# A change to a kernel

A Trainium2 kernel in raw Bass. Each change is traced through the code before it is run; then its result is given, and at the end why.

## The inputs

From the reference program:

~~~python
kernel_name = 'mk_xattn_ffn_d1_seqx_r8_5ab14e'
~~~

The reference program's inputs, by name, type and shape:

~~~text
x: float32 [4, 256, 256]
itok_BxS_13_99985: int32 [4, 256]
ctx_2048: float32 [4, 256, 256]
L0_ffn_gate_W_packed: int32 [2048, 128]
L0_ffn_gate_scales: float32 [2048, 8]
L0_ffn_up_W_packed: int32 [2048, 128]
L0_ffn_up_scales: float32 [2048, 8]
L0_ffn_down_W_packed: int32 [256, 1024]
L0_ffn_down_scales: float32 [256, 64]
~~~

## The kernel

This version passes the check below.

~~~python
import concourse.bass as bass
from concourse import mybir
from contextlib import ExitStack
P = 128
TOKENS, D = 1024, 256
TT = TOKENS // P
KT = D // P
CHUNK = 512
CT = CHUNK // P
E = 4
EF = E * 256
QI = E * KT
EI = 2 * QI
PER_EXPERT = 12500 // E
EPS = 1e-5
WARM_UP = 10
N = 2048
NT = N // P
NPAIR = NT // 2
BLOCK = 32
FP4_SHIFT = 64.0
EARLY = 2
LATE = NPAIR - EARLY
H_AT = {5: 2, 6: 3, 14: 4, 15: 5}
W_AT = {7: 0, 8: 1, 12: 2, 13: 3}
STATS_AT = {1: (1, 0), 2: (1, 1), 10: (2, 0), 11: (2, 1)}
NORM_AT = {3: (1, 0), 4: (1, 1), 12: (2, 0), 13: (2, 1)}
MASK_AT = {4: 4, 5: 5, 6: 6, 7: 7}
DECODE_AT = {5: 0, 9: 1}
def xattn_ffn(nc, x, tok, ctx_w, gate_w, gate_s, up_w, up_s, down_w, down_s, out):
    fp32, f32r, bf16 = mybir.dt.float32, mybir.dt.float32r, mybir.dt.bfloat16
    i32, u16, fp8 = mybir.dt.int32, mybir.dt.uint16, mybir.dt.float8e4
    ALU, ACT = mybir.AluOpType, mybir.ActivationFunctionType
    ds = bass.ds
    stack = ExitStack()
    with stack:
        def sb(name, shape, dt):
            return stack.enter_context(nc.sbuf_tensor(name, shape, dt))
        def sem(name):
            return stack.enter_context(nc.semaphore(name))
        x_sb = sb("x_sb", [P, TT, D], fp32)
        pick = sb("pick", [TT, TT, P], bf16)
        ident = sb("ident", [P, P], fp32)
        neg_half = sb("neg_half", [P, TT], fp32)
        zeros = sb("zeros", [P, CHUNK], bf16)
        warm = sb("warm", [1, 2], fp32)
        stats = sb("stats", [P, TT, 6], fp32)
        mean_var = sb("mean_var", [P, TT, 2], fp32)
        var = sb("var", [P, TT], fp32)
        rstd = sb("rstd", [P, TT], fp32)
        ctx_sb = sb("ctx_sb", [P, TT * D], fp32)
        def all_masks(words):
            return words.bitcast(bf16).rearrange("p (j e t) -> p j e t", j=CT, e=E)
        d_pk = sb("d_pk", [P, KT * N // 2], i32)
        words = CT * E * P // 2
        small = d_pk[0:TT, words:]
        tok_sb = small[:, 0:P]
        below = small[:, P:3 * P].bitcast(fp32).rearrange("j (k t) -> j k t", k=2)
        mask_row = small[:, 3 * P:5 * P].bitcast(bf16).rearrange("j (e t) -> j e t", e=E)
        mask = (all_masks(d_pk[:, 0:words]), all_masks(ctx_sb[:, 0:words]))
        outT_sb = ctx_sb[:, 0:KT * CHUNK].rearrange("p (h t) -> p h t", h=KT)
        h_sb = sb("h_sb", [P, CT, D], fp32)
        cT_hi = sb("cT_hi", [P, KT, EF], f32r)
        cT_lo = sb("cT_lo", [P, KT, EF], f32r)
        hT_hi = sb("hT_hi", [P, KT, TOKENS], f32r)
        hT_lo = sb("hT_lo", [P, KT, TOKENS], f32r)
        act_sb = sb("act_sb", [P, 2, CHUNK], fp32)
        prod_sb = sb("prod_sb", [P, 2, CHUNK], fp32)
        prod_hi = sb("prod_hi", [P, 2, CHUNK], f32r)
        prod_lo = sb("prod_lo", [P, 2, CHUNK], f32r)
        gu_pk = sb("gu_pk", [P, 2, NT * 128], i32)
        gu_sc = sb("gu_sc", [P, 2, NPAIR, 16], fp32)
        d_sc = sb("d_sc", [P, KT * N // BLOCK], fp32)
        d_scx = sb("d_scx", [P, KT, 128], fp32)
        code_hi = sb("code_hi", [P, 512], u16)
        code_lh = sb("code_lh", [P, 512], u16)
        code_mag = sb("code_mag", [P, 512], u16)
        code_sgn = sb("code_sgn", [P, 512], u16)
        gu_code = sb("gu_code", [P, 512], u16)
        d_code = sb("d_code", [P, 256], u16)
        gu_nat = sb("gu_nat", [P, 2, 2, D], fp32)
        d_nat = sb("d_nat", [P, KT, 2, P], fp32)
        wgu_hi = sb("wgu_hi", [P, 2, KT, N], f32r)
        wgu_lo = sb("wgu_lo", [P, 2, KT, N], f32r)
        wd_hi = sb("wd_hi", [P, NT * D], f32r)
        wd_lo = sb("wd_lo", [P, NT * D], f32r)
        bank = [stack.enter_context(nc.psum_tensor(f"bank{b}", [P, 512], fp32)) for b in range(8)]
        ps_z = bank[0:2]
        ps_y = (bank[4:6], bank[2:4])
        ps_gate, ps_up, ps_o = (bank[0], bank[2]), (bank[1], bank[3]), bank[4:6]
        ps_h, ps_w = bank[6], bank[7]
        ps_mask = bank[4:6] + bank[2:4] + bank[2:4] * 2
        ps_out = (bank[6], bank[7])
        s_tok = sem("s_tok")
        s_x, s_ctx = [sem("s_x0"), sem("s_x1"), sem("s_x2")], [sem("s_ctx0"), sem("s_ctx1")]
        s_gusc, s_dsc = sem("s_gusc"), sem("s_dsc")
        s_gupk, s_dpk = [sem("s_gupk0"), sem("s_gupk1")], sem("s_dpk")
        s_out = [sem(f"s_out{n}") for n in range(4)]
        warm_ok = sem("warm_ok")
        pick_ok, ident_ok, pow_ok = sem("pick_ok"), sem("ident_ok"), sem("pow_ok")
        scales_ok = sem("scales_ok")
        mask_step, mask_rows = sem("mask_step"), sem("mask_rows")
        mask_ps, mask_ok = sem("mask_ps"), sem("mask_ok")
        ln_step = sem("ln_step")
        var_ready = sem("var_ready")
        rstd_ready = sem("rstd_ready")
        cT_ps, cT_hi_ok, cT_lo_ok = sem("cT_ps"), sem("cT_hi_ok"), sem("cT_lo_ok")
        h_ready = sem("h_ready")
        h_ps, h_hi_ok, h_lo_ok = sem("h_ps"), sem("h_hi_ok"), sem("h_lo_ok")
        z_ready = sem("z_ready")
        silu_ready = sem("silu_ready")
        a_ready = sem("a_ready")
        am_ready = sem("am_ready")
        a_hi_ok, a_lo_ok = sem("a_hi_ok"), sem("a_lo_ok")
        y_done = sem("y_done")
        x1_ready = sem("x1_ready")
        gu_step, d_step = sem("gu_step"), sem("d_step")
        gu_codes, d_codes = sem("gu_codes"), sem("d_codes")
        gu_nat_ok, d_nat_ok = sem("gu_nat_ok"), sem("d_nat_ok")
        w_ps, w_hi_ok, w_lo_ok = sem("w_ps"), sem("w_hi_ok"), sem("w_lo_ok")
        gate_ready, up_ready = sem("gate_ready"), sem("up_ready")
        gelu_ready = sem("gelu_ready")
        inter_ready = sem("inter_ready")
        i_hi_ok, i_lo_ok = sem("i_hi_ok"), sem("i_lo_ok")
        o_ready = sem("o_ready")
        outT_ok = sem("outT_ok")
        out_ps = sem("out_ps")
        res_ready = sem("res_ready")
        def piece_gu_late(t, m):
            return 2 * EARLY + 3 * t + 1 + m
        def piece_d_early(t):
            return 2 * EARLY + 3 * t
        def piece_d_late(t):
            return 2 * EARLY + 2 * LATE + t
        def piece_d(t):
            return piece_d_early(t) if t < LATE else piece_d_late(t)
        def finished(batch, half):
            t0 = CT * (batch % 2)
            return slice(2 * half, 2 * half + 2) if batch == 0 else slice(t0, t0 + CT)
        x_v = x.rearrange("(j p) d -> p j d", p=P)
        out_v = out.rearrange("(j p) d -> p j d", p=P)
        chunk_cols = [slice(c * CHUNK, (c + 1) * CHUNK) for c in range(2)]
        block = stack.enter_context(nc.Block())
        @block.sync
        def _(sp):
            ctx_v = ctx_w.rearrange("(b p) c -> p b c", p=P)
            ctx_blocks = ctx_sb[:, :].rearrange("p (b c) -> p b c", b=TT)
            for half in range(2):
                tiles = slice(2 * half, 2 * half + 2)
                sp.dma_start(x_sb[:, tiles, :], x_v[:, tiles, :]).then_inc(s_x[half], 16)
            sp.dma_start(tok_sb[:, :], tok.rearrange("(j p) -> j p", p=P)).then_inc(s_tok, 16)
            for half in range(2):
                blocks = slice(CT * half, CT * half + CT)
                sp.dma_start(ctx_blocks[:, blocks, :], ctx_v[:, blocks, :]).then_inc(s_ctx[half], 16)
            sp.dma_start(x_sb[:, CT:TT, :], x_v[:, CT:TT, :]).then_inc(s_x[2], 16)
            for m, s in enumerate((gate_s, up_s)):
                sp.dma_start(gu_sc[:, m, :, :],
                             s.rearrange("(p g i) b -> p g (i b)", g=NPAIR, i=2)).then_inc(s_gusc, 16)
            sp.dma_start(d_sc[:, :].rearrange("p (h b) -> p h b", h=KT),
                         down_s.rearrange("(h p) b -> p h b", p=P)).then_inc(s_dsc, 16)
            for part in range(2):
                cols = slice(part * N // 2, (part + 1) * N // 2)
                for m, w in enumerate((gate_w, up_w)):
                    sp.dma_start(gu_pk[:, m, cols],
                                 w.rearrange("(p i) c -> p (i c)", i=NT)[:, cols]).then_inc(s_gupk[part], 16)
            sp.wait_ge(mask_ok, TT)
            sp.wait_ge(am_ready, QI)
            sp.dma_start(d_pk[:, :].rearrange("p (h c) -> p h c", h=KT),
                         down_w.rearrange("(h p) c -> p h c", p=P)).then_inc(s_dpk, 16)
            for n in range(4):
                sp.wait_ge(res_ready, n + 1)
                sp.dma_start(out_v[:, 2 * n:2 * n + 2, :], x_sb[:, 2 * n:2 * n + 2, :]).then_inc(s_out[n], 16)
            for n in range(4):
                sp.wait_ge(s_out[n], 16)
        @block.gpsimd
        def _(pool):
            nc.gpsimd.memset(zeros[:, :], 0.0).then_inc(warm_ok, 1)
            nc.gpsimd.memset(pick[:, :, :], 0.0).then_inc(pick_ok, 1)
            nc.gpsimd.memset(ident[:, :], 0.0).then_inc(ident_ok, 1)
            nc.gpsimd.memset(neg_half[:, :], -0.5).then_inc(pow_ok, 1)
            pool.wait_ge(pick_ok, 1)
            nc.gpsimd.affine_select(out=pick[:, :, :], in_=pick[:, :, :], compare_op=ALU.not_equal, fill=1.0,
                                    base=0, pattern=[[-1, TT], [0, P]], channel_multiplier=1).then_inc(pick_ok, 1)
            pool.wait_ge(ident_ok, 1)
            nc.gpsimd.affine_select(out=ident[:, :], in_=ident[:, :], compare_op=ALU.not_equal, fill=1.0,
                                    base=0, pattern=[[-1, P]], channel_multiplier=1).then_inc(ident_ok, 1)
            pool.wait_ge(pow_ok, 1)
            def inv_std(batch, half=1):
                pool.wait_ge(var_ready, half + 1 if batch == 0 else batch + 2)
                t = finished(batch, half)
                nc.gpsimd.tensor_tensor(rstd[:, t], var[:, t], neg_half[:, t], ALU.pow).then_inc(rstd_ready, 1)
            def masked(n):
                c, e = n // QI, n % QI // KT
                pool.wait_ge(a_ready, n + 1)
                if n % QI == 0:
                    pool.wait_ge(mask_ok, CT * (c + 1))
                item = prod_sb[:, n % 2, :].rearrange("p (j t) -> p j t", j=CT)
                nc.gpsimd.tensor_tensor(item, item, mask[c][:, :, e, :],
                                        ALU.mult).then_inc(am_ready, 1)
            def dequant_gu(g):
                pool.wait_ge(gu_codes, g + 1)
                for m in range(2):
                    nc.gpsimd.tensor_tensor(
                        gu_nat[:, m, :, :].rearrange("p i (b c) -> p (i b) c", c=BLOCK),
                        gu_code[:, 256 * m:256 * (m + 1)].bitcast(fp8).rearrange("p (b c) -> p b c", c=BLOCK),
                        gu_sc[:, m, g, :].unsqueeze(2).to_broadcast([P, 16, BLOCK]),
                        ALU.mult).then_inc(gu_nat_ok, 1)
            def dequant_d(g):
                pool.wait_ge(d_codes, g + 1)
                nc.gpsimd.tensor_tensor(
                    d_nat[:, :, :, :].rearrange("p h i q -> p h q i"),
                    d_code[:, :].bitcast(fp8).rearrange("p (h q i) -> p h q i", h=KT, i=2),
                    d_scx[:, :, :].unsqueeze(3).to_broadcast([P, KT, P, 2]),
                    ALU.mult).then_inc(d_nat_ok, 1)
            def lo_inter(n, u):
                pool.wait_ge(i_hi_ok, n + 1)
                nc.gpsimd.tensor_tensor(prod_lo[:, u, :], prod_sb[:, u, :], prod_hi[:, u, :].bitcast(fp32),
                                        ALU.subtract).then_inc(i_lo_ok, 1)
            inv_std(0, 0)
            inv_std(0, 1)
            masked(0)
            masked(1)
            masked(2)
            inv_std(1)
            pool.wait_ge(s_gusc, 32)
            nc.gpsimd.tensor_scalar(gu_sc[:, :, :, :].rearrange("p m g b -> p (m g b)"),
                                    gu_sc[:, :, :, :].rearrange("p m g b -> p (m g b)"),
                                    FP4_SHIFT, 1.0, ALU.mult, ALU.mult).then_inc(scales_ok, 1)
            pool.wait_ge(s_dsc, 16)
            nc.gpsimd.tensor_scalar(d_scx[:, :, :].rearrange("p h (b s) -> p (h b) s", s=2),
                                    d_sc[:, :].unsqueeze(2).to_broadcast([P, KT * N // BLOCK, 2]),
                                    FP4_SHIFT, 1.0, ALU.mult, ALU.mult).then_inc(scales_ok, 1)
            pool.wait_ge(scales_ok, 2)
            for n in range(3, EI):
                masked(n)
                if n in DECODE_AT:
                    dequant_gu(DECODE_AT[n])
                if n == 11:
                    inv_std(2)
            dequant_d(0)
            for t in range(NPAIR):
                if t < LATE:
                    dequant_gu(t + EARLY)
                lo_inter(2 * t, 0)
                if t + 1 < NPAIR:
                    dequant_d(t + 1)
                lo_inter(2 * t + 1, 1)
                if t == 1:
                    inv_std(3)
            with pool.Fori(NPAIR, 2 * NPAIR) as t:
                for u in range(2):
                    lo_inter(2 * t + u, u)
        def products(psum, terms, first=True, last=True):
            n = 0
            for w_hi, w_lo, m_hi, m_lo in terms:
                for w, m in ((w_hi, m_hi), (w_hi, m_lo), (w_lo, m_hi)):
                    mm = nc.tensor.matmul(psum, w, m, start=first and n == 0,
                                          stop=last and n == 3 * len(terms) - 1, skip_group_check=True)
                    n += 1
            return mm
        @block.tensor
        def _(pe):
            def spread_mask(j):
                if j >= CT:
                    pe.wait_ge(mask_ok, j - 1)
                nc.tensor.matmul(ps_mask[j][:, :], pick[:, j, :], mask_row[:, :, :],
                                 start=True, stop=True).then_inc(mask_ps, 1)
            def transpose_h(piece, psum, taken=None):
                pe.wait_ge(h_ready, CT * (piece // 2 + 1))
                if taken is not None:
                    pe.wait_ge(h_lo_ok, taken)
                for j in range(CT):
                    mm = nc.tensor.transpose(psum[:, j * P:(j + 1) * P],
                                             h_sb[:, j, piece % 2 * P:(piece % 2 + 1) * P], ident[:, :])
                mm.then_inc(h_ps, 1)
            def transpose_gu(g, m, piece):
                if piece:
                    pe.wait_ge(w_lo_ok, piece)
                pe.wait_ge(gu_nat_ok, 2 * g + m + 1)
                for kt in range(KT):
                    for i in range(2):
                        c = (2 * kt + i) * P
                        mm = nc.tensor.transpose(ps_w[:, c:c + P], gu_nat[:, m, i, kt * P:(kt + 1) * P],
                                                 ident[:, :])
                mm.then_inc(w_ps, 1)
            def transpose_d(g, piece):
                pe.wait_ge(w_lo_ok, piece)
                pe.wait_ge(d_nat_ok, g + 1)
                for i in range(2):
                    for hb in range(KT):
                        c = (2 * i + hb) * P
                        mm = nc.tensor.transpose(ps_w[:, c:c + P], d_nat[:, hb, i, :], ident[:, :])
                mm.then_inc(w_ps, 1)
            def expert_in(n):
                c, q = n // QI, n % QI
                if n >= 2:
                    pe.wait_ge(a_ready, n - 1)
                for kt in range(KT):
                    if n == 0:
                        pe.wait_ge(cT_lo_ok, kt + 1)
                    if q == 0:
                        pe.wait_ge(h_lo_ok, 2 * c + kt + 1)
                    mm = products(ps_z[n % 2][:, :],
                                  [(cT_hi[:, kt, q * P:(q + 1) * P], cT_lo[:, kt, q * P:(q + 1) * P],
                                    hT_hi[:, kt, chunk_cols[c]], hT_lo[:, kt, chunk_cols[c]])],
                                  first=kt == 0, last=kt == KT - 1)
                mm.then_inc(z_ready, 1)
            def expert_out(n):
                c, e, f = n // QI, n % QI // KT, n % KT
                pe.wait_ge(a_lo_ok, n + 1)
                for j in range(CT):
                    cols = slice(j * P, (j + 1) * P)
                    mm = products(ps_y[c][j // 2][:, j % 2 * D:(j % 2 + 1) * D],
                                  [(prod_hi[:, n % 2, cols], prod_lo[:, n % 2, cols],
                                    cT_hi[:, f, e * D:(e + 1) * D], cT_lo[:, f, e * D:(e + 1) * D])],
                                  first=n % QI == 0 and j % 2 == 0, last=n % QI == QI - 1)
                mm.then_inc(y_done, 1)
            def gate_up(n):
                c, i = n // NT, n % NT
                for m, (psum, ready) in enumerate(((ps_gate, gate_ready), (ps_up, up_ready))):
                    products(psum[n % 2][:, :],
                             [(wgu_hi[:, m, kt, i * P:(i + 1) * P], wgu_lo[:, m, kt, i * P:(i + 1) * P],
                               hT_hi[:, kt, chunk_cols[c]], hT_lo[:, kt, chunk_cols[c]]) for kt in range(KT)]
                             ).then_inc(ready, 1)
            def down(n):
                i, u = n % NT, n % 2
                w = [slice(i * D + hb * P, i * D + (hb + 1) * P) for hb in range(KT)]
                pe.wait_ge(i_hi_ok, n + 1)
                for hb in range(KT):
                    nc.tensor.matmul(ps_o[hb][:, :], wd_hi[:, w[hb]], prod_hi[:, u, :], start=i == 0, stop=False)
                    nc.tensor.matmul(ps_o[hb][:, :], wd_lo[:, w[hb]], prod_hi[:, u, :], start=False, stop=False)
                pe.wait_ge(i_lo_ok, n + 1)
                for hb in range(KT):
                    mm = nc.tensor.matmul(ps_o[hb][:, :], wd_hi[:, w[hb]], prod_lo[:, u, :], start=False,
                                          stop=i == NT - 1)
                    if i == NT - 1:
                        mm.then_inc(o_ready, 1)
            def transpose_out(c):
                pe.wait_ge(outT_ok, KT * (c + 1))
                for pair in range(2):
                    for j in range(2):
                        for hb in range(KT):
                            t = (2 * pair + j) * P
                            mm = nc.tensor.transpose(ps_out[pair][:, (2 * j + hb) * P:(2 * j + hb + 1) * P],
                                                     outT_sb[:, hb, t:t + P], ident[:, :])
                    mm.then_inc(out_ps, 1)
            pe.wait_ge(warm_ok, 1)
            for n in range(WARM_UP):
                nc.tensor.matmul(bank[6][:, :], zeros[:, 0:P], zeros[:, :], start=True, stop=True)
            pe.wait_ge(ident_ok, 2)
            def transpose_c(half):
                pe.wait_ge(s_ctx[half], 16)
                for kt in range(KT):
                    for b in range(4):
                        r = (4 * half + b) * D + kt * P
                        mm = nc.tensor.transpose(bank[2 * half + kt][:, b * P:(b + 1) * P],
                                                 ctx_sb[:, r:r + P], ident[:, :])
                    mm.then_inc(cT_ps, 1)
            transpose_c(0)
            pe.wait_ge(pick_ok, 2)
            pe.wait_ge(mask_rows, 1)
            for j in range(CT):
                spread_mask(j)
            for j in range(CT):
                pe.wait_ge(h_ready, j + 1)
                for kt, psum in enumerate((ps_h, ps_w)):
                    mm = nc.tensor.transpose(psum[:, j * P:(j + 1) * P],
                                             h_sb[:, j, kt * P:(kt + 1) * P], ident[:, :])
                    if j == CT - 1:
                        mm.then_inc(h_ps, 1)
            expert_in(0)
            pe.wait_ge(mask_ok, CT)
            transpose_c(1)
            expert_in(1)
            for n in range(2, EI):
                if n == QI // 2:
                    pe.wait_ge(cT_lo_ok, 4)
                expert_in(n)
                expert_out(n - 2)
                if n in MASK_AT:
                    if n == min(MASK_AT):
                        pe.wait_ge(cT_lo_ok, 4)
                    spread_mask(MASK_AT[n])
                if n in H_AT:
                    transpose_h(H_AT[n], ps_h, taken=H_AT[n])
                if n in W_AT:
                    transpose_gu(W_AT[n] // 2, W_AT[n] % 2, W_AT[n])
            expert_out(EI - 2)
            pe.wait_ge(h_lo_ok, 6)
            pe.wait_ge(w_lo_ok, 2)
            pe.wait_ge(a_ready, EI)
            for t in range(NPAIR):
                if t > 0:
                    pe.wait_ge(w_lo_ok, 2 * (t + 1) if t < EARLY else piece_gu_late(t - EARLY, 1) + 1)
                gate_up(2 * t)
                if t == 0:
                    expert_out(EI - 1)
                transpose_d(t, piece_d(t))
                if t > 0:
                    down(2 * t - 1)
                if t == 0:
                    pe.wait_ge(x1_ready, 4)
                if t == NPAIR - 1:
                    transpose_h(6, ps_h)
                    pe.wait_ge(w_lo_ok, piece_d(t) + 1)
                    transpose_h(7, ps_w)
                gate_up(2 * t + 1)
                if t < LATE:
                    transpose_gu(t + EARLY, 0, piece_gu_late(t, 0))
                else:
                    pe.wait_ge(w_lo_ok, piece_d(t) + 1)
                down(2 * t)
                if t < LATE:
                    transpose_gu(t + EARLY, 1, piece_gu_late(t, 1))
            pe.wait_ge(h_lo_ok, 8)
            for n in range(NT, 2 * NT):
                gate_up(n)
                if n == NT + 1:
                    transpose_out(0)
                down(n - 1)
            down(2 * NT - 1)
            transpose_out(1)
        @block.scalar
        def _(act):
            def hi_part(dst, src):
                return nc.scalar.activation(dst, src, ACT.Copy)
            def take_mask(j):
                act.wait_ge(mask_ps, j + 1)
                nc.scalar.copy(mask[j // CT][:, j % CT, :, :].rearrange("p e t -> p (e t)"),
                               ps_mask[j][:, :]).then_inc(mask_ok, 1)
            def hi_h(piece, psum):
                act.wait_ge(h_ps, piece + 1)
                hi_part(hT_hi[:, piece % 2, chunk_cols[piece // 2 % 2]], psum[:, :]).then_inc(h_hi_ok, 1)
            def silu(n):
                act.wait_ge(z_ready, n + 1)
                nc.scalar.activation(act_sb[:, n % 2, :], ps_z[n % 2][:, :], ACT.Silu).then_inc(silu_ready, 1)
            def hi_a(n):
                act.wait_ge(am_ready, n + 1)
                if n >= 2:
                    act.wait_ge(y_done, n - 1)
                hi_part(prod_hi[:, n % 2, :], prod_sb[:, n % 2, :]).then_inc(a_hi_ok, 1)
            def hi_gu(g, m, piece):
                act.wait_ge(w_ps, piece + 1)
                hi_part(wgu_hi[:, m, :, ds(g * D, D)],
                        ps_w[:, :].rearrange("p (k n) -> p k n", k=KT)).then_inc(w_hi_ok, 1)
            def hi_d(g, piece):
                act.wait_ge(w_ps, piece + 1)
                hi_part(wd_hi[:, ds(g * 2 * D, 2 * D)], ps_w[:, :]).then_inc(w_hi_ok, 1)
            def gelu(n, u):
                act.wait_ge(gate_ready, n + 1)
                nc.scalar.activation(act_sb[:, u, :], ps_gate[u][:, :],
                                     ACT.Gelu_apprx_tanh).then_inc(gelu_ready, 1)
            def hi_inter(n, u):
                act.wait_ge(inter_ready, n + 1)
                hi_part(prod_hi[:, u, :], prod_sb[:, u, :]).then_inc(i_hi_ok, 1)
            def take_out(c):
                act.wait_ge(o_ready, KT * c + 1)
                nc.scalar.copy(outT_sb[:, 0, :], ps_o[0][:, :]).then_inc(outT_ok, 1)
            act.wait_ge(pow_ok, 1)
            nc.scalar.activation(warm[:, 0:1], neg_half[0:1, 0:1], ACT.Silu)
            def hi_c(half, kt):
                act.wait_ge(cT_ps, 2 * half + kt + 1)
                hi_part(cT_hi[:, kt, half * 512:half * 512 + 512], bank[2 * half + kt][:, :]).then_inc(cT_hi_ok, 1)
            hi_c(0, 0)
            hi_c(0, 1)
            hi_h(0, ps_h)
            hi_h(1, ps_w)
            for j in range(CT):
                take_mask(j)
            silu(0)
            hi_c(1, 0)
            silu(1)
            hi_a(0)
            hi_c(1, 1)
            for n in range(2, EI):
                silu(n)
                hi_a(n - 1)
                if n in MASK_AT:
                    take_mask(MASK_AT[n])
                if n in H_AT:
                    hi_h(H_AT[n], ps_h)
                if n in W_AT:
                    hi_gu(W_AT[n] // 2, W_AT[n] % 2, W_AT[n])
            hi_a(EI - 1)
            nc.scalar.activation(warm[:, 1:2], neg_half[0:1, 0:1], ACT.Gelu_apprx_tanh)
            def chunk0_pair(t, early, last=False):
                gelu(2 * t, 0)
                hi_d(t, piece_d_early(t) if early else piece_d_late(t))
                hi_inter(2 * t, 0)
                if last:
                    hi_h(6, ps_h)
                    hi_h(7, ps_w)
                gelu(2 * t + 1, 1)
                if early:
                    hi_gu(t + EARLY, 0, piece_gu_late(t, 0))
                hi_inter(2 * t + 1, 1)
                if early:
                    hi_gu(t + EARLY, 1, piece_gu_late(t, 1))
            with act.Fori(0, LATE) as t:
                chunk0_pair(t, True)
            with act.Fori(LATE, NPAIR - 1) as t:
                chunk0_pair(t, False)
            chunk0_pair(NPAIR - 1, False, last=True)
            gelu(NT, 0)
            hi_inter(NT, 0)
            take_out(0)
            gelu(NT + 1, 1)
            hi_inter(NT + 1, 1)
            with act.Fori(NPAIR + 1, 2 * NPAIR) as t:
                for u in range(2):
                    gelu(2 * t + u, u)
                    hi_inter(2 * t + u, u)
            take_out(1)
        @block.vector
        def _(dve):
            tt, ts, stt = nc.vector.tensor_tensor, nc.vector.tensor_scalar, nc.vector.scalar_tensor_tensor
            def lo_part(dst, src, hi):
                return tt(dst, src, hi.bitcast(fp32), ALU.subtract)
            def ln_stats(batch, half):
                t0, base = CT * (batch % 2), 8 * batch
                for j in range(t0 + 2 * half, t0 + 2 * half + 2):
                    nc.vector.bn_stats(stats[:, j, :], x_sb[:, j, :]).then_inc(ln_step, 1)
                dve.wait_ge(ln_step, base + 4 * half + 2)
                for j in range(t0 + 2 * half, t0 + 2 * half + 2):
                    nc.vector.bn_aggr(mean_var[:, j, :], stats[:, j, :]).then_inc(ln_step, 1)
                if batch == 0 or half == 1:
                    dve.wait_ge(ln_step, base + 4 * half + 4)
                    tiles = finished(batch, half)
                    ts(var[:, tiles], mean_var[:, tiles, 1], EPS, None, ALU.add).then_inc(var_ready, 1)
            def normalise(batch, half):
                dve.wait_ge(rstd_ready, half + 1 if batch == 0 else batch + 2)
                for k in (2 * half, 2 * half + 1):
                    j = CT * (batch % 2) + k
                    ts(h_sb[:, k, :], x_sb[:, j, :], mean_var[:, j, 0:1], rstd[:, j:j + 1],
                       ALU.subtract, ALU.mult).then_inc(h_ready, 1)
            def lo_h(piece, psum):
                dve.wait_ge(h_hi_ok, piece + 1)
                kt, cols = piece % 2, chunk_cols[piece // 2 % 2]
                lo_part(hT_lo[:, kt, cols], psum[:, :], hT_hi[:, kt, cols]).then_inc(h_lo_ok, 1)
            def gated(n):
                if n >= 2:
                    dve.wait_ge(a_lo_ok, n - 1)
                dve.wait_ge(silu_ready, n + 1)
                tt(prod_sb[:, n % 2, :], act_sb[:, n % 2, :], ps_z[n % 2][:, :], ALU.mult).then_inc(a_ready, 1)
            def lo_a(n):
                dve.wait_ge(a_hi_ok, n + 1)
                lo_part(prod_lo[:, n % 2, :], prod_sb[:, n % 2, :], prod_hi[:, n % 2, :]).then_inc(a_lo_ok, 1)
            def residual1(c, pair):
                dve.wait_ge(y_done, QI * (c + 1))
                tiles = slice(CT * c + 2 * pair, CT * c + 2 * pair + 2)
                tt(x_sb[:, tiles, :], x_sb[:, tiles, :],
                   ps_y[c][pair][:, :].rearrange("p (j d) -> p j d", j=2), ALU.add).then_inc(x1_ready, 1)
            def decode(pk, n, shape, out_code, step, done, g):
                def v(tensor):
                    return tensor[:, 0:n].rearrange(shape[0], **shape[1])
                nib_hi, nib = v(code_hi), v(code_lh)
                shl, land, lor = ALU.logical_shift_left, ALU.bitwise_and, ALU.bitwise_or
                ts(nib_hi, pk, 4, 0x0f00, shl, land).then_inc(step, 1)
                dve.wait_ge(step, 4 * g + 1)
                stt(nib, pk, 0x000f, nib_hi, land, lor).then_inc(step, 1)
                dve.wait_ge(step, 4 * g + 2)
                ts(code_mag[:, 0:n], code_lh[:, 0:n], 2, 0x1c1c, shl, land).then_inc(step, 1)
                ts(code_sgn[:, 0:n], code_lh[:, 0:n], 4, 0x8080, shl, land).then_inc(step, 1)
                dve.wait_ge(step, 4 * g + 4)
                tt(out_code, code_mag[:, 0:n], code_sgn[:, 0:n], lor).then_inc(done, 1)
            gu_half = gu_pk[:, :, :].bitcast(u16).rearrange("p m (g c two) -> p m g c two", g=NPAIR, two=2)
            d_half = d_pk[:, :].bitcast(u16).rearrange("p (h q g two) -> p h g q two", h=KT, g=NPAIR, two=2)
            def decode_gu(g):
                decode(gu_half[:, :, ds(g, 1), :, 0], 512, ("p (m o c) -> p m o c", dict(m=2, o=1)),
                       gu_code[:, :], gu_step, gu_codes, g)
            def decode_d(g):
                decode(d_half[:, :, ds(g, 1), :, 0], 256, ("p (h o q) -> p h o q", dict(h=KT, o=1)),
                       d_code[:, :], d_step, d_codes, g)
            def lo_gu(g, m, piece):
                dve.wait_ge(w_hi_ok, piece + 1)
                cols = ds(g * D, D)
                lo_part(wgu_lo[:, m, :, cols], ps_w[:, :].rearrange("p (k n) -> p k n", k=KT),
                        wgu_hi[:, m, :, cols]).then_inc(w_lo_ok, 1)
            def lo_d(g, piece):
                dve.wait_ge(w_hi_ok, piece + 1)
                cols = ds(g * 2 * D, 2 * D)
                lo_part(wd_lo[:, cols], ps_w[:, :], wd_hi[:, cols]).then_inc(w_lo_ok, 1)
            for half in range(2):
                dve.wait_ge(s_x[half], 16)
                ln_stats(0, half)
            dve.wait_ge(s_tok, 16)
            for k in range(2):
                ts(below[:, k, :], tok_sb[:, :], float((k + 2) * PER_EXPERT), None,
                   ALU.is_lt).then_inc(mask_step, 1)
            ts(mask_row[:, 0, :], tok_sb[:, :], float(PER_EXPERT), None, ALU.is_lt)
            ts(mask_row[:, 3, :], tok_sb[:, :], float(3 * PER_EXPERT), None, ALU.is_ge)
            normalise(0, 0)
            normalise(0, 1)
            dve.wait_ge(mask_step, 2)
            for k in range(2):
                op = stt(mask_row[:, k + 1, :], tok_sb[:, :], float((k + 1) * PER_EXPERT), below[:, k, :],
                         ALU.is_ge, ALU.mult)
            op.then_inc(mask_rows, 1)
            def lo_c(half, kt):
                dve.wait_ge(cT_hi_ok, 2 * half + kt + 1)
                cols = slice(half * 512, half * 512 + 512)
                lo_part(cT_lo[:, kt, cols], bank[2 * half + kt][:, :], cT_hi[:, kt, cols]).then_inc(cT_lo_ok, 1)
            for kt in range(KT):
                lo_c(0, kt)
                lo_h(kt, (ps_h, ps_w)[kt])
            gated(0)
            lo_c(1, 0)
            dve.wait_ge(s_x[2], 16)
            dve.wait_ge(s_gupk[0], 32)
            for n in range(1, EI):
                gated(n)
                lo_a(n - 1)
                if n == 1:
                    lo_c(1, 1)
                if n in H_AT:
                    lo_h(H_AT[n], ps_h)
                if n in W_AT:
                    lo_gu(W_AT[n] // 2, W_AT[n] % 2, W_AT[n])
                if n in DECODE_AT:
                    decode_gu(DECODE_AT[n])
                if n in (9, 10):
                    residual1(0, n - 9)
                if n == 10:
                    dve.wait_ge(x1_ready, 2)
                if n in STATS_AT:
                    ln_stats(*STATS_AT[n])
                if n in NORM_AT:
                    normalise(*NORM_AT[n])
            dve.wait_ge(s_dpk, 16)
            decode_d(0)
            lo_a(EI - 1)
            dve.wait_ge(s_gupk[1], 32)
            def multiply(n, u):
                dve.wait_ge(gelu_ready, n + 1)
                dve.wait_ge(up_ready, n + 1)
                tt(prod_sb[:, u, :], act_sb[:, u, :], ps_up[u][:, :], ALU.mult).then_inc(inter_ready, 1)
            def chunk0_pair(t, early, first=False, last=False):
                if early:
                    decode_gu(t + EARLY)
                multiply(2 * t, 0)
                if first:
                    residual1(1, 0)
                    residual1(1, 1)
                lo_d(t, piece_d_early(t) if early else piece_d_late(t))
                if not last:
                    decode_d(t + 1)
                else:
                    lo_h(6, ps_h)
                    lo_h(7, ps_w)
                multiply(2 * t + 1, 1)
                if early:
                    lo_gu(t + EARLY, 0, piece_gu_late(t, 0))
                    lo_gu(t + EARLY, 1, piece_gu_late(t, 1))
            chunk0_pair(0, True, first=True)
            chunk0_pair(1, True)
            dve.wait_ge(x1_ready, 4)
            ln_stats(3, 0)
            ln_stats(3, 1)
            chunk0_pair(2, True)
            normalise(3, 0)
            normalise(3, 1)
            with dve.Fori(3, LATE) as t:
                chunk0_pair(t, True)
            with dve.Fori(LATE, NPAIR - 1) as t:
                chunk0_pair(t, False)
            chunk0_pair(NPAIR - 1, False, last=True)
            def take_out(c):
                dve.wait_ge(o_ready, KT * c + 2)
                nc.vector.tensor_copy(outT_sb[:, 1, :], ps_o[1][:, :]).then_inc(outT_ok, 1)
            def residual2(c):
                for pair in range(2):
                    n = 2 * c + pair
                    tiles = slice(2 * n, 2 * n + 2)
                    dve.wait_ge(out_ps, n + 1)
                    tt(x_sb[:, tiles, :], x_sb[:, tiles, :],
                       ps_out[pair][:, :].rearrange("p (j h) -> p j h", j=2), ALU.add).then_inc(res_ready, 1)
            multiply(NT, 0)
            take_out(0)
            multiply(NT + 1, 1)
            residual2(0)
            with dve.Fori(NPAIR + 1, 2 * NPAIR) as t:
                for u in range(2):
                    multiply(2 * t + u, u)
            take_out(1)
            residual2(1)
_IN = [("x", (TOKENS, D), "float32"), ("itok_BxS_13_99985", (TOKENS,), "int32"), ("ctx_2048", (EF, D), "float32"),
       ("L0_ffn_gate_W_packed", (N, D // 2), "int32"), ("L0_ffn_gate_scales", (N, D // BLOCK), "float32"),
       ("L0_ffn_up_W_packed", (N, D // 2), "int32"), ("L0_ffn_up_scales", (N, D // BLOCK), "float32"),
       ("L0_ffn_down_W_packed", (D, N // 2), "int32"), ("L0_ffn_down_scales", (D, N // BLOCK), "float32")]
def kernel(**inputs):
    import numpy as np
    import concourse.bacc as bacc
    from concourse.bass_utils import run_bass_kernel_spmd
    nc = bacc.Bacc("TRN2", target_bir_lowering=False, num_devices=1)
    arrays, args = {}, []
    for name, shape, dtype in _IN:
        a = np.ascontiguousarray(inputs[name]).reshape(shape)
        arrays[f"in_{name}"] = a
        args.append(nc.dram_tensor(f"in_{name}", a.shape, mybir.dt.from_np(a.dtype), kind="ExternalInput").ap())
    args.append(nc.dram_tensor("out_x", (TOKENS, D), mybir.dt.float32, kind="ExternalOutput").ap())
    xattn_ffn(nc, *args)
    result = run_bass_kernel_spmd(nc, [arrays], core_ids=[0])
    return result.results[0]["out_x"].reshape(4, 256, 256)
~~~

## The check

Each version is built for the chip and then run in the instruction-level simulator with its race detector on. The run must end, and the outputs must be finite and agree with the reference within bounds. A version can fail by a data race, a semaphore race, a deadlock, NaN or inf, wrong values, a read of memory that it has not written, or a refusal by the build. The simulator fills memory that was never written with NaN and refuses most reads of bytes that still belong to an earlier tile. The race detector takes semaphore waits and drains, with what follows from them, as order. Queue order serves between TensorE's matmuls and transposes, except in the row-tile case below; on another engine it does not order a compute instruction's write after an earlier compute instruction's read, whatever the distance. It also counts as data races, when nothing orders them, two engines on one PSUM bank and 32-partition quadrant, reads included; two matmuls from different row tiles of one tiling mode into one bank and quadrant; and two Pool instructions in which different Q7 cores both read or both write the same 16 partitions, the cores being counted from each operand's start partition. A wait on an engine's compute instruction covers its earlier compute instructions. Most reads of SBUF or PSUM bytes last written under another tensor's name are refused, padding included.

## Change 1, to the kernel above

~~~diff
--- before.py
+++ after.py
@@ -39,10 +39,8 @@
         def sem(name):
             return stack.enter_context(nc.semaphore(name))
         x_sb = sb("x_sb", [P, TT, D], fp32)
-        pick = sb("pick", [TT, TT, P], bf16)
         ident = sb("ident", [P, P], fp32)
         neg_half = sb("neg_half", [P, TT], fp32)
-        zeros = sb("zeros", [P, CHUNK], bf16)
         warm = sb("warm", [1, 2], fp32)
         stats = sb("stats", [P, TT, 6], fp32)
         mean_var = sb("mean_var", [P, TT, 2], fp32)
@@ -54,9 +52,9 @@
         d_pk = sb("d_pk", [P, KT * N // 2], i32)
         words = CT * E * P // 2
         small = d_pk[0:TT, words:]
-        tok_sb = small[:, 0:P]
-        below = small[:, P:3 * P].bitcast(fp32).rearrange("j (k t) -> j k t", k=2)
-        mask_row = small[:, 3 * P:5 * P].bitcast(bf16).rearrange("j (e t) -> j e t", e=E)
+        below = small[:, 0:2 * P].bitcast(fp32).rearrange("j (k t) -> j k t", k=2)
+        mask_row = small[:, 2 * P:4 * P].bitcast(bf16).rearrange("j (e t) -> j e t", e=E)
+        pick = small[:, 4 * P:8 * P].bitcast(bf16).rearrange("k (j t) -> k j t", j=TT)
         mask = (all_masks(d_pk[:, 0:words]), all_masks(ctx_sb[:, 0:words]))
         outT_sb = ctx_sb[:, 0:KT * CHUNK].rearrange("p (h t) -> p h t", h=KT)
         h_sb = sb("h_sb", [P, CT, D], fp32)
@@ -65,9 +63,10 @@
         hT_hi = sb("hT_hi", [P, KT, TOKENS], f32r)
         hT_lo = sb("hT_lo", [P, KT, TOKENS], f32r)
         act_sb = sb("act_sb", [P, 2, CHUNK], fp32)
-        prod_sb = sb("prod_sb", [P, 2, CHUNK], fp32)
-        prod_hi = sb("prod_hi", [P, 2, CHUNK], f32r)
-        prod_lo = sb("prod_lo", [P, 2, CHUNK], f32r)
+        zeros = act_sb[:, 0, 0:CHUNK // 2].bitcast(bf16)
+        prod_sb = [sb("prod0", [P, CHUNK], fp32), sb("prod1", [P, CHUNK], fp32), None]
+        prod_hi = sb("prod_hi", [P, 3, CHUNK], f32r)
+        prod_lo = sb("prod_lo", [P, 3, CHUNK], f32r)
         gu_pk = sb("gu_pk", [P, 2, NT * 128], i32)
         gu_sc = sb("gu_sc", [P, 2, NPAIR, 16], fp32)
         d_sc = sb("d_sc", [P, KT * N // BLOCK], fp32)
@@ -79,7 +78,9 @@
         gu_code = sb("gu_code", [P, 512], u16)
         d_code = sb("d_code", [P, 256], u16)
         gu_nat = sb("gu_nat", [P, 2, 2, D], fp32)
+        tok_sb = gu_nat[0:TT, 0, 0, 0:P].bitcast(i32)
         d_nat = sb("d_nat", [P, KT, 2, P], fp32)
+        prod_sb[2] = d_nat[:, :, :, :].rearrange("p h i n -> p (h i n)")
         wgu_hi = sb("wgu_hi", [P, 2, KT, N], f32r)
         wgu_lo = sb("wgu_lo", [P, 2, KT, N], f32r)
         wd_hi = sb("wd_hi", [P, NT * D], f32r)
@@ -194,7 +195,7 @@
                 pool.wait_ge(a_ready, n + 1)
                 if n % QI == 0:
                     pool.wait_ge(mask_ok, CT * (c + 1))
-                item = prod_sb[:, n % 2, :].rearrange("p (j t) -> p j t", j=CT)
+                item = prod_sb[n % 3][:, :].rearrange("p (j t) -> p j t", j=CT)
                 nc.gpsimd.tensor_tensor(item, item, mask[c][:, :, e, :],
                                         ALU.mult).then_inc(am_ready, 1)
             def dequant_gu(g):
@@ -214,7 +215,7 @@
                     ALU.mult).then_inc(d_nat_ok, 1)
             def lo_inter(n, u):
                 pool.wait_ge(i_hi_ok, n + 1)
-                nc.gpsimd.tensor_tensor(prod_lo[:, u, :], prod_sb[:, u, :], prod_hi[:, u, :].bitcast(fp32),
+                nc.gpsimd.tensor_tensor(prod_lo[:, 1 - u, :], prod_sb[1 - u][:, :], prod_hi[:, 1 - u, :].bitcast(fp32),
                                         ALU.subtract).then_inc(i_lo_ok, 1)
             inv_std(0, 0)
             inv_std(0, 1)
@@ -311,7 +312,7 @@
                 for j in range(CT):
                     cols = slice(j * P, (j + 1) * P)
                     mm = products(ps_y[c][j // 2][:, j % 2 * D:(j % 2 + 1) * D],
-                                  [(prod_hi[:, n % 2, cols], prod_lo[:, n % 2, cols],
+                                  [(prod_hi[:, n % 3, cols], prod_lo[:, n % 3, cols],
                                     cT_hi[:, f, e * D:(e + 1) * D], cT_lo[:, f, e * D:(e + 1) * D])],
                                   first=n % QI == 0 and j % 2 == 0, last=n % QI == QI - 1)
                 mm.then_inc(y_done, 1)
@@ -323,7 +324,7 @@
                                hT_hi[:, kt, chunk_cols[c]], hT_lo[:, kt, chunk_cols[c]]) for kt in range(KT)]
                              ).then_inc(ready, 1)
             def down(n):
-                i, u = n % NT, n % 2
+                i, u = n % NT, 1 - n % 2
                 w = [slice(i * D + hb * P, i * D + (hb + 1) * P) for hb in range(KT)]
                 pe.wait_ge(i_hi_ok, n + 1)
                 for hb in range(KT):
@@ -357,10 +358,6 @@
                                                  ctx_sb[:, r:r + P], ident[:, :])
                     mm.then_inc(cT_ps, 1)
             transpose_c(0)
-            pe.wait_ge(pick_ok, 2)
-            pe.wait_ge(mask_rows, 1)
-            for j in range(CT):
-                spread_mask(j)
             for j in range(CT):
                 pe.wait_ge(h_ready, j + 1)
                 for kt, psum in enumerate((ps_h, ps_w)):
@@ -368,6 +365,10 @@
                                              h_sb[:, j, kt * P:(kt + 1) * P], ident[:, :])
                     if j == CT - 1:
                         mm.then_inc(h_ps, 1)
+            pe.wait_ge(pick_ok, 2)
+            pe.wait_ge(mask_rows, 1)
+            for j in range(CT):
+                spread_mask(j)
             expert_in(0)
             pe.wait_ge(mask_ok, CT)
             transpose_c(1)
@@ -376,7 +377,8 @@
                 if n == QI // 2:
                     pe.wait_ge(cT_lo_ok, 4)
                 expert_in(n)
-                expert_out(n - 2)
+                if n >= 3:
+                    expert_out(n - 3)
                 if n in MASK_AT:
                     if n == min(MASK_AT):
                         pe.wait_ge(cT_lo_ok, 4)
@@ -385,7 +387,8 @@
                     transpose_h(H_AT[n], ps_h, taken=H_AT[n])
                 if n in W_AT:
                     transpose_gu(W_AT[n] // 2, W_AT[n] % 2, W_AT[n])
-            expert_out(EI - 2)
+            for n in range(EI - 3, EI):
+                expert_out(n)
             pe.wait_ge(h_lo_ok, 6)
             pe.wait_ge(w_lo_ok, 2)
             pe.wait_ge(a_ready, EI)
@@ -393,8 +396,6 @@
                 if t > 0:
                     pe.wait_ge(w_lo_ok, 2 * (t + 1) if t < EARLY else piece_gu_late(t - EARLY, 1) + 1)
                 gate_up(2 * t)
-                if t == 0:
-                    expert_out(EI - 1)
                 transpose_d(t, piece_d(t))
                 if t > 0:
                     down(2 * t - 1)
@@ -436,9 +437,9 @@
                 nc.scalar.activation(act_sb[:, n % 2, :], ps_z[n % 2][:, :], ACT.Silu).then_inc(silu_ready, 1)
             def hi_a(n):
                 act.wait_ge(am_ready, n + 1)
-                if n >= 2:
-                    act.wait_ge(y_done, n - 1)
-                hi_part(prod_hi[:, n % 2, :], prod_sb[:, n % 2, :]).then_inc(a_hi_ok, 1)
+                if n >= 3:
+                    act.wait_ge(y_done, n - 2)
+                hi_part(prod_hi[:, n % 3, :], prod_sb[n % 3][:, :]).then_inc(a_hi_ok, 1)
             def hi_gu(g, m, piece):
                 act.wait_ge(w_ps, piece + 1)
                 hi_part(wgu_hi[:, m, :, ds(g * D, D)],
@@ -452,7 +453,7 @@
                                      ACT.Gelu_apprx_tanh).then_inc(gelu_ready, 1)
             def hi_inter(n, u):
                 act.wait_ge(inter_ready, n + 1)
-                hi_part(prod_hi[:, u, :], prod_sb[:, u, :]).then_inc(i_hi_ok, 1)
+                hi_part(prod_hi[:, 1 - u, :], prod_sb[1 - u][:, :]).then_inc(i_hi_ok, 1)
             def take_out(c):
                 act.wait_ge(o_ready, KT * c + 1)
                 nc.scalar.copy(outT_sb[:, 0, :], ps_o[0][:, :]).then_inc(outT_ok, 1)
@@ -538,13 +539,13 @@
                 kt, cols = piece % 2, chunk_cols[piece // 2 % 2]
                 lo_part(hT_lo[:, kt, cols], psum[:, :], hT_hi[:, kt, cols]).then_inc(h_lo_ok, 1)
             def gated(n):
-                if n >= 2:
-                    dve.wait_ge(a_lo_ok, n - 1)
+                if n >= 3:
+                    dve.wait_ge(a_lo_ok, n - 2)
                 dve.wait_ge(silu_ready, n + 1)
-                tt(prod_sb[:, n % 2, :], act_sb[:, n % 2, :], ps_z[n % 2][:, :], ALU.mult).then_inc(a_ready, 1)
+                tt(prod_sb[n % 3][:, :], act_sb[:, n % 2, :], ps_z[n % 2][:, :], ALU.mult).then_inc(a_ready, 1)
             def lo_a(n):
                 dve.wait_ge(a_hi_ok, n + 1)
-                lo_part(prod_lo[:, n % 2, :], prod_sb[:, n % 2, :], prod_hi[:, n % 2, :]).then_inc(a_lo_ok, 1)
+                lo_part(prod_lo[:, n % 3, :], prod_sb[n % 3][:, :], prod_hi[:, n % 3, :]).then_inc(a_lo_ok, 1)
             def residual1(c, pair):
                 dve.wait_ge(y_done, QI * (c + 1))
                 tiles = slice(CT * c + 2 * pair, CT * c + 2 * pair + 2)
@@ -633,14 +634,14 @@
             def multiply(n, u):
                 dve.wait_ge(gelu_ready, n + 1)
                 dve.wait_ge(up_ready, n + 1)
-                tt(prod_sb[:, u, :], act_sb[:, u, :], ps_up[u][:, :], ALU.mult).then_inc(inter_ready, 1)
+                tt(prod_sb[1 - u][:, :], act_sb[:, u, :], ps_up[u][:, :], ALU.mult).then_inc(inter_ready, 1)
             def chunk0_pair(t, early, first=False, last=False):
+                if first:
+                    residual1(1, 0)
+                    residual1(1, 1)
                 if early:
                     decode_gu(t + EARLY)
                 multiply(2 * t, 0)
-                if first:
-                    residual1(1, 0)
-                    residual1(1, 1)
                 lo_d(t, piece_d_early(t) if early else piece_d_late(t))
                 if not last:
                     decode_d(t + 1)
~~~

### Trace

1. The diff in order.
   - `pick` and `zeros` lose their own tensors.
   - `below` and `mask_row` shift inside `small` (`d_pk`), and `pick` joins them.
   - `zeros` becomes a view of `act_sb`; `prod_sb` becomes a list of three; `prod_hi` and `prod_lo` get three slots.
   - `tok_sb` goes into `gu_nat`, and `prod_sb[2]` into `d_nat`.
   - `masked`, `expert_out`, `hi_a`, `gated`, `lo_a` use `n % 3`, with the `y_done` and `a_lo_ok` waits moved one back.
   - `lo_inter`, `down`, `hi_inter`, `multiply` use slot `1 - u`.
   - PE does the first h transposes before the masks, runs `expert_out(n - 3)`, and drains 13 to 15 before the FFN.
   - `residual1(1, *)` moves ahead of `decode_gu` and `multiply(0)`.

2. Shapes. `words` = 4*4*128/2 = 1024, so `small` has 1024 words. `below` takes 0:256, `mask_row` 256:512 (512 bf16 = 4*128), `pick` 512:1024 (1024 bf16 = 8*128). They are disjoint and end exactly at the edge. `mask[0]` takes words 0:1024 of `d_pk`, below them. `zeros` is 256 fp32 = 512 bf16. `tok_sb` is 8 by 128 words. The `d_nat` view is 2*2*128 = 512 fp32. Every view keeps one tensor name, and all operands start at partition 0.

3. Space in bytes per partition, since the total is large. `x_sb` 8192; `ident` through `rstd` 872; `ctx_sb` and `d_pk` 16384; `h_sb` 4096; cT and hT 32768; `act_sb` 4096; prod0/1 4096; `prod_hi`/`prod_lo` 12288; `gu_pk` 16384; scales 2560; codes 5632; `gu_nat` 4096; `d_nat` 2048; wgu 65536; wd 32768. The sum is 211816. The Trainium skill's SBUF page leaves 224 - 16, about 208 KiB, so about 1,000 bytes remain; padding `warm` to 32 costs 24. Growth over the old version is 4096 - 2048 - 1024 = 1024. It fits, with a small margin.

4. Can `silu(0)` overwrite `zeros` while the warm-up reads it? Pool's memset gives `warm_ok`, PE waits for it, and ten matmuls read. `silu(0)` waits `z_ready` 1 from a later matmul, and matmuls complete in order. Closed.

5. Does the DMA of `down_w` hit `pick`? SP waits `mask_ok` 8; the eighth mask copy follows `mask_ps` 8, which follows the last matmul reading `pick` and `mask_row`. Pool writes `pick` under `pick_ok`, and PE waits for 2 before reading. Closed.

6. Can `dequant_gu(0)` overwrite `tok_sb`? It waits `gu_codes` 1, incremented by DVE in `decode_gu(0)` at n = 5, later than the `stt` reads of `tok_sb`. That wait covers the earlier DVE reads. The DMA write precedes them by `s_tok` 16. The dequant then writes all of `gu_nat` before PE transposes it.

7. Three-slot rotation, n = 3: `gated(3)` writes slot 0 after `a_lo_ok` 1, so `lo_a(0)`, hence `hi_a(0)` and `masked(0)`, have finished. `hi_a(3)` waits `y_done` 1, so `expert_out(0)` has left `prod_hi` slot 0; `lo_a(0)`'s read of it is covered through `am_ready` 4 and `gated(3)`. `lo_a(3)` inherits `y_done` 1 through `a_hi_ok` 4. At n = 15: `a_lo_ok` 13 and `y_done` 13 name item 12, also slot 0. For n = 0, 1, 2 the slots are fresh. `act_sb` still has two: `silu(n)` needs `expert_in(n)`, which waits `a_ready` n - 1, the count of `gated(n-2)`.

8. Does the later `expert_out` deadlock? At DVE n = 9, `residual1(0, 0)` waits `y_done` 8, given by `expert_out(7)`, now in PE iteration 10. `expert_in(10)` needs `a_ready` 9, from `gated(8)`, already issued; `expert_out(7)` needs `a_lo_ok` 8, from DVE iteration 8. PE iteration 9 has no H, W or mask work. Iteration 8's `transpose_gu` needs `w_lo_ok` 1 and `gu_nat_ok` 2, supplied by DVE n = 7 and the Pool at n = 5. `hi_a(8)` needs `y_done` 6, from PE iteration 8. No cycle.

9. The tail. `expert_out(15)` needs `a_lo_ok` 16, from `lo_a(15)` after `decode_d(0)`; that needs `s_dpk`, whose DMA needs only `mask_ok` 8 and `am_ready` 8. `hi_a(15)` needs `y_done` 13, given in iteration 15. Then DVE's `residual1` gets `y_done` 16 without any FFN result. PE's `x1_ready` 4 follows, so banks 2 and 3 are free before `gate_up(1)`. `gate_up(0)` uses banks 0 and 1 after `a_ready` 16 and shares nothing with the residual read.

10. Can `dequant_d(0)` overwrite slot 2 while item 14 is in use? It waits `d_codes` 1. `decode_d(0)` follows `lo_a(14)`, which waited `a_hi_ok` 15, so `hi_a(14)` is done too. `lo_a(15)` comes after `decode_d(0)` but reads slot 0, not `d_nat`. PE reads only `prod_hi` and `prod_lo` of item 14. Closed.

11. FFN slots. `multiply(0)` writes `prod1`, last used by item 13; `multiply(1)` writes `prod0`, last used by item 15. DVE queue order does not suffice after a read, but `a_lo_ok` 14 and 16 go to PE, which runs those products before `gate_up(0)` and `up_ready`. `hi_inter` and `lo_inter` follow the same chain. For item n, `down(n)` uses `1 - n % 2`, equal to `1 - u` in all writers, in chunk 1 also (n = 16 gives 1). Reuse: `gate_up(2t)` follows `down(2t - 2)`, which waited `i_lo_ok`; `gate_up(2t + 1)` follows `down(2t - 1)`. Middle trip t = 4 holds the same.

12. The prologue. DVE issues `normalise(0, *)` before `mask_rows`, and ACT does `hi_h` before `take_mask`, so PE's new order meets no cycle. Masks 0 to 3 go to banks 4, 5, 2, 3; `transpose_c(1)` and `expert_out(0)` still follow `mask_ok` 4. Chunk 1's first product reaches bank 2 in iteration 11, after masks 4 to 7 were taken (`masked(8)` waited `mask_ok` 8). Accumulation starts are per bank as before.

13. Weighing. No fault is met. The riskiest new access is slot 2 in `d_nat` against `dequant_d(0)`, closed by `pool.wait_ge(d_codes, g + 1)` with `lo_a(14)` ahead of `decode_d(0)`. The remaining doubt is the space margin of about 1,000 bytes. The forecast is a pass.

Verdict before the run: it passes the check (chance of passing: 88 in 100).

### Result

The version passed the check.

## Why change 1 passed

A near version failed with a data race:

~~~text
RaceCondition: Single-core race (core 0)
WRITE(h_sb) without proper synchronization with prior op READ(h_sb) which is PE instruction #10, but this WRITE is only synchronized with PE instructions through #0.
Prior Instruction I-245 :  PE Matmult out=[dt.float32@bank6_set:[[512, 128], [1, 512]]] in=[dt.bfloat16@h_sb_set:[[2048, 128], [1, 512]], dt.bfloat16@h_sb_set:[[2048, 128], [1, 128]]] start_tensor_calc=True stop_tensor_calc=True tile_size=(128, 128) tile_position=(0, 0) 
[cut]
~~~

From that version to this one:

~~~diff
--- before.py
+++ after.py
@@ -59,5 +59,4 @@
         outT_sb = ctx_sb[:, 0:KT * CHUNK].rearrange("p (h t) -> p h t", h=KT)
         h_sb = sb("h_sb", [P, CT, D], fp32)
-        zeros = h_sb[:, 0, :].bitcast(bf16)
         cT_hi = sb("cT_hi", [P, KT, EF], f32r)
         cT_lo = sb("cT_lo", [P, KT, EF], f32r)
@@ -65,4 +64,5 @@
         hT_lo = sb("hT_lo", [P, KT, TOKENS], f32r)
         act_sb = sb("act_sb", [P, 2, CHUNK], fp32)
+        zeros = act_sb[:, 0, 0:CHUNK // 2].bitcast(bf16)
         prod_sb = [sb("prod0", [P, CHUNK], fp32), sb("prod1", [P, CHUNK], fp32), None]
         prod_hi = sb("prod_hi", [P, 3, CHUNK], f32r)
~~~

The easiest place to break was the new home of `zeros`. The ten warm-up matmuls read it on PE, so the next writer of those bytes needs a wait that follows them.

In this version `zeros` is `act_sb[:, 0, 0:CHUNK // 2].bitcast(bf16)`. Its next writer is `silu(0)`, after `act.wait_ge(z_ready, n + 1)`. `expert_in(0)` increments `z_ready` after the warm-up on the same queue. The check says that a wait on an engine's compute instruction covers its earlier compute instructions, and the TensorE page says that matmuls complete in program order. PE's `pe.wait_ge(warm_ok, 1)` also carries the Pool memset into that chain.

The near version had `zeros = h_sb[:, 0, :].bitcast(bf16)`. Its message names a PE matmult reading `h_sb` for both operands into bank6, which is the warm-up matmul, and a write ordered with PE only "through #0". The writer is likely the first `normalise(0, 0)`: it waits on `rstd_ready`, which comes from DVE statistics and Pool, and no PE instruction leads to it. The rule, from the check and the message, is that a write after another engine's read needs a wait that follows the read.

The other reuses close too: `decode_d(0)` follows `lo_a(14)` before `dequant_d(0)` writes `d_nat`, and `gu_codes` follows the last reads of `tok_sb`.

On a chip. No chip run of this version is shown, and a pass in the simulator leaves that open.

The trace in hindsight. The forecast was right. Step 4 decided the place where the near version failed: `silu(0)` waits for `z_ready`, which a later matmul gives. The recount gives 211816 bytes against about 208 KiB, a margin of about 1,000 and a growth of 1024. Slots 13, 14 and 15 fall on 1, 2 and 0, and `y_done` 13 names item 12. Step 13 ranked the `d_nat` slot as riskiest and left the space margin as a doubt; the pass settles that the build accepts the space. No step rested on left-out lines.

To carry over. When a scratch operand read by early warm-up matmuls is moved into a tensor with another use, find the first later writer of those bytes and check that its wait leads back to a PE compute instruction or drain at or after the last warm-up matmul.
